# A change to a kernel

A Trainium2 kernel in raw Bass. Each change is traced through the code before it is run; then its result is given, and at the end why.

## The inputs

From the reference program:

~~~python
kernel_name = 'mk_vit_tower_postln_d2_tok_img512_r4_1fc5e0'
~~~

The reference program's inputs, by name, type and shape:

~~~text
x: float32 [32, 3, 96, 96]
L0_tok_W_main: float32 [64, 768]
L0_tok_b_main: float32 [64]
L0_tok_W_sx: float32 [16, 768]
L0_tok_b_sx: float32 [16]
L0_tok_W_sy: float32 [16, 768]
L0_tok_b_sy: float32 [16]
L0_tok_ln_g: float32 [128]
L0_tok_ln_b: float32 [128]
L0_attn_ke_w1: float32 [128, 128]
L0_attn_ke_b1: float32 [128]
L0_attn_ke_w2: float32 [128, 64]
L0_attn_ke_b2: float32 [64]
L0_attn_qe_w1: float32 [128, 128]
L0_attn_qe_b1: float32 [128]
L0_attn_qe_w2: float32 [128, 64]
L0_attn_qe_b2: float32 [64]
L0_attn_amp_w: float32 [128, 64]
L0_attn_amp_b: float32 [64]
L0_attn_v_w: float32 [128, 128]
L0_attn_v_b: float32 [128]
L0_attn_ln_g: float32 [128]
L0_attn_ln_b: float32 [128]
L0_attn_out_w: float32 [128, 128]
L0_attn_out_b: float32 [128]
L0_ffn_gamma: float32 [128]
L0_ffn_beta: float32 [128]
L0_ffn_Wd: float32 [64, 128, 128]
L0_ffn_spline_bases: float32 [64, 128, 16]
L0_ffn_spline_slopes: float32 [64, 128, 16]
L0_ffn_Wu: float32 [64, 128, 128]
L0_ffn_scale: float32 [64]
L1_attn_W_qkvb: float32 [1544, 128]
L1_attn_W_o: float32 [128, 512]
L1_attn_ln_g: float32 [128]
L1_attn_ln_b: float32 [128]
L1_ffn_gate_w: float32 [8, 128]
L1_ffn_w1: float32 [8, 512, 128]
L1_ffn_w2: float32 [8, 128, 512]
L1_ffn_w3: float32 [8, 512, 128]
L1_ffn_sw1: float32 [512, 128]
L1_ffn_sw2: float32 [128, 512]
~~~

## The kernel

This version passes the check below. Parts that the changes do not touch are left out, as marked.

~~~python
from contextlib import ExitStack
import concourse.bass as bass
from concourse import mybir
from concourse.alu_op_type import AluOpType as ALU
F32 = mybir.dt.float32
BF16 = mybir.dt.bfloat16
I32 = mybir.dt.int32
U8 = mybir.dt.uint8
ACT = mybir.ActivationFunctionType
X = mybir.AxisListType.X
D = 128
NIMG, NPATCH = 32, 36
TI = 11
PI = 3 * NPATCH
# ... lines 15 to 24 stand in the diff
E0, E1 = 64, 8
GRID = 16
NH, HD = 8, 64
# ... lines 28 to 30 left out
TILES4 = [(0, 4), (4, 8), (8, 11)]
TILES9 = [(0, 4), (4, 8), (8, 9)]
# ... lines 33 to 35 left out
ROWS = ["tok_g", "tok_b", "v_b", "out_b", "l1_g", "l1_b"]
# ... lines 37 to 43 left out
CAT, NCONST = places()
def vit_kernel(nc, A, out, stop=99, dbg=None):
    with ExitStack() as ctx:
        def sb(name, shape, dt=F32):
            return ctx.enter_context(nc.sbuf_tensor(name, shape, dt))
        cst = sb("cst", [128, NCONST])
        C = {n: cst[:, a:b] for n, (a, b) in CAT.items()}
        rows = sb("rows", [128, len(ROWS) * 128])
        R = {n: rows[:, i * 128:(i + 1) * 128] for i, n in enumerate(ROWS)}
# ... lines 53 to 60 stand in the diff
        regW = sb("regW", [128, 2 * E0 * 128])
        wd, wu = regW[:, 0:E0 * 128], regW[:, E0 * 128:]
        W1 = E1 * INNER
# ... lines 64 to 70 stand in the diff
        B = [sb(f"B{i}", [128, NI if i < 4 else N + 128]) for i in range(6)]
        HA = sb("HA", [128, TI, 128])
        HB = sb("HB", [128, TI, 128])
        stats = sb("stats", [128, TI, 6])
        mv = sb("mv", [128, TI, 2])
        rstd = sb("rstd", [128, TI])
        mhalf = sb("mhalf", [128, TI])
# ... lines 78 to 92 left out
        pos = sb("pos", [128, NT])
# ... lines 94 to 123 left out
        beta = sb("beta", [128, NT, NH])
# ... lines 125 to 131 left out
        ps = ctx.enter_context(nc.psum_tensor("ps", [128, 4096], F32))
        def bank(b, n=512, p=128):
            return ps[0:p, b * 512:b * 512 + n]
        S = {}
# ... lines 136 to 144 stand in the diff
             "accs_copied", "hn_ready", "posrow_ready")
        sems("tab_split", "tab_high", "tab_low", "tab_ps", "tab_used", "mask_ready", "mask_used", "hs_ready", "h2_ready", "h2T_ready", "rows_used")
        sems("qk_ps", "v_ps", "relu_done", "vb_done", "prod_done", "ft_ps", "ft_done", "gram_ps", "nt_done", "gram_used", "beta_ps", "beta_done", "xT_ps", "xT_done",
             "n_ps", "n_done", "w_done", "n2_ps", "n2_done", "a_ps", "a_done", "n4_done", "x_ps", "x8_done", "e_ps", "m_ps", "m_done", "masks_done", "grams_copied", "e_done",
             "d_done", "t_ps", "o_ps", "o_done", "ot_ps", "ot_done", "y_ps", "y_done", "l1_step", "rv_done", "scales_done")
        sems("h3_ready", "h3T_ready", "gate_ps", "s1_ps", "s1_used", "sh_ps", "up_ps", "silu_done", "up_used", "g_done",
             "y1_ps", "y1_copied", "ov_up_ready", "ov_down_ready", "ffn_wd_used", "h3T_ps", "top_ready", "wtop_exp", "es_copied")
        block = ctx.enter_context(nc.Block())
        count = {}
# ... lines 154 to 163 left out
        def post(ins, name):
            ins.then_inc(S[name], 1)
            count[name] = count.get(name, 0) + 1
# ... lines 167 to 177 stand in the diff
                   nt_done=4, grams_copied=4, masks_done=4, n_ps=2, n_done=2, w_done=2, n2_ps=2, n2_done=2, a_ps=2, a_done=2,
# ... lines 179 to 185 left out
        SHARED = [(i, *cg) for i, cg in enumerate([(c, g) for c in range(4) for g in range(2)] + [(c, 2) for c in range(4)])]
        def shared_bank(n):
            return (5 if n < 8 else 6) + n % 2
        def wait_tile(eng, j):
            return lambda name, c: eng.wait_ge(S[name], j * PER[name] + c)
        @block.sync
        def _(sp):
# ... lines 193 to 201 stand in the diff
            load(scale_row[:], A["scale"].partition_broadcast(128), "in_const")
            load(attw[:], A["attw"], "in_att")
            load(wd, A["wd"], "in_wd")
            load(wu, A["wu"], "in_wu")
# ... lines 206 to 212 stand in the diff
                sp.wait_ge(S["win_ps"], 2 * (HG + LG))
                for dst, n in ((w1, "w1"), (sw1, "sw1"), (sw2, "sw2")):
                    load(dst, A[n], "in_ffn")
                sp.wait_ge(S["y_done"], NT - 1)
                sp.wait_ge(S["v_ps"], NT)
                sp.wait_ge(S["masks_done"], 4 * NT)
                load(w3, A["w3"], "in_ffn2")
                load(w2, A["w2"], "in_ffn2")
            if stop < 5:
# ... lines 222 to 231 stand in the diff
                sp.dma_start(dbg[:, 0:N], HA[:, 0:NT, :].rearrange("p a b -> p (a b)")).then_inc(S["stored"], 16)
            elif stop == 4:
                sp.wait_ge(S["h3_ready"], NT)
                sp.dma_start(dbg[:, 0:N], HB[:, 0:NT, :].rearrange("p a b -> p (a b)")).then_inc(S["stored"], 16)
            else:
                sp.wait_ge(S["y_final"], NT)
                sp.dma_start(out, HA[:, 0:NT, :]).then_inc(S["stored"], 16)
            sp.wait_ge(S["stored"], 16)
# ... lines 240 to 349 stand in the diff
                    for i in range(j + 1):
# ... lines 351 to 364 left out
                for j in range(NT):
# ... lines 366 to 375 left out
                    if j == 6:
                        pe.wait_ge(S["pair_cols"], r + 1)
                        for c in range(2):
# ... lines 379 to 395 stand in the diff
                    pe.wait_ge(S["unsort_used"], n - 2)
# ... lines 397 to 657 left out
                return
# ... lines 659 to 666 stand in the diff
            def up(k):
# ... lines 668 to 705 left out
                unsort(1, i)
# ... lines 707 to 780 stand in the diff
            def posrow(r, o):
                act.wait_ge(S["rows_ps"], r + 1)
                post(nc.scalar.activation(B[3][:, 0:N], ps[:, o:o + N], ACT.Copy), "posrow_ready")
# ... lines 784 to 799 left out
            act.wait_ge(S["pairs_ready"], 1)
            post(nc.scalar.activation(B[4][:, 0:N].rearrange("p (g n) -> p g n", g=3),
                                      ps[:, 1536:3072].rearrange("p (g n) -> p g n", g=3)[:, :, 0:384], ACT.Identity,
                                      scale=Cc["gamma"], bias=Cc["beta"]), "sorted_ready")
# ... lines 804 to 860 left out
            def shared_up(n):
                _, c, g = SHARED[n]
# ... lines 863 to 878 left out
            for j in range(NT):
# ... lines 880 to 896 left out
                for h in range(2):
                    w("e_ps", h + 1)
                    nc.scalar.activation(first[:, 4 * h:4 * h + 4, :], bank(E_BANK[h], 256).rearrange("p (h e) -> p h e", h=4),
                                         ACT.Copy).then_inc(S["e_done"], 1)
# ... lines 901 to 916 left out
                nc.scalar.activation(outT, bank(OT_BANK), ACT.Copy).then_inc(S["ot_done"], 1)
# ... lines 918 to 921 left out
# ... lines 922 to 931 stand in the diff
# ... lines 932 to 957 left out
        def _(pool):
# ... lines 959 to 978 stand in the diff
            post(nc.gpsimd.tensor_tensor(tab_lo, tab[0:E0, :], tab_lo, ALU.subtract), "tab_split")
            pool.wait_ge(S["in_wd"], 16)
            pool.wait_ge(S["in_wu"], 16)
            pool.wait_ge(S["pairs_ready"], 1)
# ... lines 983 to 1000 left out
            def gram_masks(j, q):
# ... lines 1002 to 1005 left out
                nc.gpsimd.tensor_tensor(smm[j % 2][:, two, :], grams[:, q % 2, :, 128:256],
                                        C["maskS"].unsqueeze(1).to_broadcast([128, 2, 128]), ALU.mult).then_inc(S["masks_done"], 1)
            for j in range(NT + 2):
# ... lines 1009 to 1018 left out
                if j < NT:
# ... lines 1020 to 1022 left out
                    nc.gpsimd.tensor_tensor(hb[:, j % 2, :], HA[:, j, :], R["l1_b"], ALU.add).then_inc(S["hb_ready"], 1)
            if stop > 4:
                unsort(3 * NT)
        @block.vector
# ... lines 1027 to 1079 stand in the diff
                step(nc.vector.tensor_scalar(tmp, src, 0.0, times, ALU.is_gt, ALU.mult))
                step(nc.vector.tensor_scalar(src, src, 0.0, times, ALU.is_lt, ALU.mult))
                step(nc.vector.tensor_tensor(dst, tmp, src, ALU.subtract))
            sign(tsig8[:], tsum[:], srow[:], 8.0)
# ... lines 1084 to 1132 stand in the diff
            step(nc.vector.tensor_reduce(kmax[:], key[:], X, ALU.max))
            step(nc.vector.tensor_tensor(oh[:, :, 0, :], key[:], kmax[:].unsqueeze(2).to_broadcast([128, NT, E0]), ALU.is_equal))
# ... lines 1135 to 1179 left out
                done(dve, nc.vector.tensor_copy(ovx[0:1, :], ps[0:1, 512:512 + NOV]), "pairs_ready")
# ... lines 1181 to 1235 left out
            for g in range(1, GRID):
                m = masks[:, g % 2, :]
                dve.wait_ge(S["mask_ready"], g)
                for c in range(3):
# ... lines 1240 to 1243 left out
                    src = ps[:, o:o + 1024].rearrange("p (v n) -> p v n", v=2)[:, :, 0:384]
                    dst = picked[:, :, c * 384:(c + 1) * 384]
# ... lines 1246 to 1260 left out
            def own(ins):
# ... lines 1262 to 1404 left out
def pack(a):
# ... lines 1406 to 1433 stand in the diff
            "l1_g": a["L1_attn_ln_g"], "l1_b": a["L1_attn_ln_b"]}
    o["rows"] = np.concatenate([rows[n] for n in ROWS])
# ... lines 1436 to 1481 left out
def kernel(**inputs):
# ... lines 1483 to 1487 left out
    A = {k: nc.dram_tensor(f"in_{k}", v.shape, F32, kind="ExternalInput").ap() for k, v in packed.items()}
# ... lines 1489 to 1492 left out
~~~

## The check

Each version is built for the chip and then run in the instruction-level simulator with its race detector on. The run must end, and the outputs must be finite and agree with the reference within bounds. A version can fail by a data race, a semaphore race, a deadlock, NaN or inf, wrong values, a read of memory that it has not written, or a refusal by the build. The simulator fills memory that was never written with NaN and refuses most reads of bytes that still belong to an earlier tile. The race detector takes semaphore waits and drains, with what follows from them, as order. Queue order serves between TensorE's matmuls and transposes, except in the row-tile case below; on another engine it does not order a compute instruction's write after an earlier compute instruction's read, whatever the distance. It also counts as data races, when nothing orders them, two engines on one PSUM bank and 32-partition quadrant, reads included; two matmuls from different row tiles of one tiling mode into one bank and quadrant; and two Pool instructions in which different Q7 cores both read or both write the same 16 partitions, the cores being counted from each operand's start partition. A wait on an engine's compute instruction covers its earlier compute instructions. Most reads of SBUF or PSUM bytes last written under another tensor's name are refused, padding included.

## Change 1, to the kernel above

~~~diff
--- before.py
+++ after.py
@@ -15,10 +15,7 @@
 NI = TI * PI
 NT = 9
 N = NT * 128
-IMG = 12 * 12
-KF = 96
-NBLK = (NIMG + 1) * IMG
-CH = 396
+KC = 6
 EPS = 1e-5
 PI32 = 3.1415927410125732
 BELOW1 = 0.99999994
@@ -53,8 +50,8 @@
         scale_row = sb("scale_row", [128, E0])
         cols = sb("cols", [128, len(COLS)])
         Cc = {n: cols[:, i:i + 1] for i, n in enumerate(COLS)}
-        regA = sb("regA", [128, 2 * NBLK])
-        blocks = regA[0:KF, :].rearrange("p (k n) -> p k n", k=2)
+        regA = sb("regA", [128, 9504])
+        patches = regA[:, 0:KC * NI].rearrange("p (k n) -> p k n", k=KC)
         tab = regA[:, 0:4096]
         tab_hi = regA[:, 4096:6144].bitcast(BF16)
         tab_lo = regA[0:E0, 6144:8192].bitcast(BF16)
@@ -64,7 +61,7 @@
         w1, w3, w2 = regW[:, 0:W1], regW[:, W1:2 * W1], regW[:, 2 * W1:3 * W1]
         sw1, sw2 = regW[:, 3 * W1:3 * W1 + INNER], regW[:, 3 * W1 + INNER:3 * W1 + 2 * INNER]
         gate = sb("gate", [128, E1])
-        tokw = sb("tokw", [KF, 8 * 256])
+        tokw = sb("tokw", [128, KC * 256])
         attw = sb("attw", [128, 7 * 128])
         qkvw = sb("qkvw", [128, 3 * 512 + 8])
         wo = sb("wo", [128, 4 * 128])
@@ -136,9 +133,9 @@
         def sems(*names):
             for n in names:
                 S[n] = ctx.enter_context(nc.semaphore(n))
-        sems("in_const", "in_tok", "in_blocks0", "in_blocks1", "in_blocks2", "in_wd", "in_wu", "in_att", "in_tab", "in_qkv", "in_ffn", "in_ffn2", "stored")
+        sems("in_const", "in_tok", "in_patches0", "in_patches1", "in_patches2", "in_wd", "in_wu", "in_att", "in_tab", "in_qkv", "in_ffn", "in_ffn2", "stored")
         sems("dve_step", "act_step", "pool_step", "consts_made", "pads_zero", "var_ready", "rstd_ready")
-        sems("tok_ps", "tok_own", "tok_used", "h0_ready", "job_ps", "job_used", "z0_ready", "phase_held", "kq_ready", "score_ready",
+        sems("tok_ps", "tok_own", "tok_used", "h0_ready", "job_ps", "job_act", "job_dve", "z_abs", "ln_ready", "phase_abs", "phase_held", "sines", "kq_ready",
              "retr_ready", "h1_ready", "h1b_ready", "z1_ready", "dve_h1b", "tab_rest", "y_final", "sgT_ready", "sig_ready", "key_ps", "key_used")
         sems("oh_ready", "rank_ps", "cnt_ready", "start_ps", "route_cols", "rows_ps", "pair_cols", "late_ps", "slots_ready", "pairs_ps", "pairs_ready",
              "perm_made", "perm_used", "unperm_made", "unsort_ps", "unsort_used", "tile_var", "tile_rstd", "hb_ready", "twice_ready", "sorted_ps", "sorted_ready", "win_ps", "upper_ps", "win_copied", "upper_copied", "upper_ready", "merged", "u_ready", "cell_ready", "first_cells", "cells_free", "ov0_ready", "yT_ps",
@@ -167,11 +164,21 @@
         def done(eng, ins, name):
             post(ins, name)
             eng.wait_ge(S[name], count[name])
-        J = {}
-        jn = 0
-        for what in ["tokT", "h0T", "w1k", "w1q", "amp", "w2k", "w2q", "v", "score", "retr", "rnT", "att", "h1T", "h1B", "z1T"]:
-            J[what] = jn
-            jn += 3
+        JOBS = [("tokT", 0, "act"), ("tokT", 1, "act"), ("h0T", 0, "act"), ("w1k", 0, "act"), ("w1q", 0, "act"), ("tokT", 2, "act"),
+                ("amp", 0, "dve"), ("v", 0, "dve"), ("h0T", 1, "act"), ("w1k", 1, "act"), ("w1q", 1, "act"), ("amp", 1, "dve"),
+                ("v", 1, "dve"), ("h0T", 2, "act"), ("w1k", 2, "act"), ("w1q", 2, "act"), ("amp", 2, "dve"), ("v", 2, "dve")]
+        JOBS += [("w2k", g, "act") for g in range(3)] + [("w2q", g, "act") for g in range(3)]
+        JOBS += [("score", 0, "dve"), ("retr", 0, "dve"), ("score", 1, "dve"), ("retr", 1, "dve"), ("rnT", 0, "act"), ("att", 0, "dve"),
+                 ("score", 2, "dve"), ("retr", 2, "dve"), ("rnT", 1, "act"), ("att", 1, "dve"), ("rnT", 2, "act"), ("att", 2, "dve")]
+        JOBS += [(what, g, "act") for what in ("h1T", "h1B", "z1T") for g in range(3)]
+        JOB = {(what, g): n for n, (what, g, _) in enumerate(JOBS)}
+        def wait_used(eng, n):
+            mine = JOBS[n][2]
+            eng.wait_ge(S["job_" + mine], sum(j[2] == mine for j in JOBS[:n + 1]))
+        def wait_full(eng, what, g):
+            n = JOB[what, g]
+            eng.wait_ge(S["job_ps"], n + 1)
+            return job_bank(n)
         def job_bank(n):
             return ((n + 6) % 8) * 512
         PER = dict(qk_ps=1, v_ps=1, relu_done=1, vb_done=1, prod_done=1, ft_ps=8, ft_done=8, gram_ps=4,
@@ -193,9 +200,8 @@
             def load(dst, src, name):
                 sp.dma_start(dst, src).then_inc(S[name], 16)
             load(tokw[:], A["tokw"], "in_tok")
-            for c in range(3):
-                a, b = 11 * IMG * c, 11 * IMG * (c + 1)
-                load(blocks[:, :, a:b], A["blocks"][:, :, a:b], f"in_blocks{c}")
+            for g, (a, b) in enumerate(TILES4):
+                load(patches[:, :, a * PI:b * PI], A["patches"][:, :, a * PI:b * PI], f"in_patches{g}")
             load(rows[:], A["rows"].partition_broadcast(128), "in_const")
             load(cst[:], A["consts"], "in_const")
             load(cols[:], A["cols"], "in_const")
@@ -206,7 +212,7 @@
             load(qkvw[:], A["qkvw"], "in_qkv")
             load(wo[:], A["wo"], "in_qkv")
             load(gate[:], A["gate"], "in_qkv")
-            sp.wait_ge(S["tok_ps"], 3)
+            sp.wait_ge(S["tok_ps"], 6)
             load(tab[0:E0, :], A["tab"], "in_tab")
             load(tab[E0:128, :], A["tab"], "in_tab")
             if stop > 3:
@@ -222,10 +228,10 @@
                 for n, v in (("in_wd", 16), ("in_wu", 16), ("in_att", 16), ("in_tab", 32), ("in_qkv", 48)):
                     sp.wait_ge(S[n], v)
             if stop == 1:
-                sp.wait_ge(S["h0_ready"], 1)
+                sp.wait_ge(S["h0_ready"], 3)
                 sp.dma_start(dbg[0:PI, :], HA[0:PI, :, :].rearrange("p a b -> p (a b)")).then_inc(S["stored"], 16)
             elif stop == 2:
-                sp.wait_ge(S["h1b_ready"], 3)
+                wait_used(sp, JOB["h1B", 2])
                 sp.dma_start(dbg[:, 0:N], HB[:, 0:NT, :].rearrange("p a b -> p (a b)")).then_inc(S["stored"], 16)
             elif stop == 3:
                 sp.wait_ge(S["h2_ready"], NT)
@@ -240,110 +246,134 @@
         @block.tensor
         def _(pe):
             I = C["ident"]
-            pe.wait_ge(S["in_tok"], 16)
-            for c in range(3):
-                pe.wait_ge(S[f"in_blocks{c}"], 16)
-                n = 0
-                for y in range(2):
-                    for x in range(2):
-                        for k in range(2):
-                            v = blocks[:, k, c * 11 * IMG:(c + 1) * 11 * IMG]
-                            v = v.rearrange("p (m y j x) -> p y x m j", y=2, x=2, j=6)[:, y, x]
-                            for i in range(2):
-                                o = (2 * c + i) * 512
-                                last = nc.tensor.matmul(ps[:, o:o + CH], tokw[:, n * 256 + i * 128:n * 256 + i * 128 + 128], v,
-                                                        start=(n == 0), stop=(n == 7))
-                            n += 1
+            def tokenize(g, far):
+                a, b = TILES4[g]
+                w = (b - a) * PI
+                for k in range(KC):
+                    last = nc.tensor.matmul(ps[:, (2 * g + far) * 512:(2 * g + far) * 512 + w],
+                                            tokw[:, k * 256 + far * 128:k * 256 + far * 128 + 128],
+                                            patches[:, k, a * PI:b * PI], start=(k == 0), stop=(k == KC - 1))
                 post(last, "tok_ps")
-            def job(n):
+            def job(what, g):
+                n = JOB[what, g]
+                assert n == count.get("job_ps", 0)
                 if n >= 8:
-                    pe.wait_ge(S["job_used"], n - 7)
+                    wait_used(pe, n - 8)
+                elif n >= 6:
+                    pe.wait_ge(S["tok_used"], 3)
+                elif n >= 2:
+                    pe.wait_ge(S["tok_used"], 2)
                 return job_bank(n)
-            def tiles_T(what, src, p, groups, w):
-                for g, (a, b) in enumerate(groups):
-                    o = job(J[what] + g)
-                    for t in range(a, b):
-                        last = nc.tensor.transpose(ps[:, o + (t - a) * w:o + (t - a) * w + w], src[0:p, t, :], I[0:p, 0:p])
-                    post(last, "job_ps")
-            def columns(what, w, src, ready):
-                for g in range(3):
-                    o = job(J[what] + g)
-                    pe.wait_ge(S["job_used"], ready + g + 1)
-                    post(nc.tensor.matmul(ps[:, o:o + CH], w, src[:, g * CH:(g + 1) * CH], start=True, stop=True), "job_ps")
+            def tiles_T(what, g, src, p, groups, w):
+                a, b = groups[g]
+                o = job(what, g)
+                for t in range(a, b):
+                    last = nc.tensor.transpose(ps[:, o + (t - a) * w:o + (t - a) * w + w], src[0:p, t, :], I[0:p, 0:p])
+                post(last, "job_ps")
+            def columns(what, g, w, src):
+                a, b = TILES4[g]
+                o = job(what, g)
+                post(nc.tensor.matmul(ps[:, o:o + (b - a) * PI], w, src[:, a * PI:b * PI], start=True, stop=True), "job_ps")
+            def rows_of(what, g, left, right):
+                a, b = TILES4[g]
+                o = job(what, g)
+                for t in range(a, b):
+                    r = right(t)
+                    w = r.shape[-1]
+                    last = nc.tensor.matmul(ps[0:PI, o + (t - a) * w:o + (t - a + 1) * w], left(t), r, start=True, stop=True)
+                post(last, "job_ps")
+            def tile_of(buf, p=128):
+                return lambda t: buf[0:p, t * PI:(t + 1) * PI]
             def att_w(i):
                 return attw[:, i * 128:(i + 1) * 128]
-            pe.wait_ge(S["in_const"], 64)
-            pe.wait_ge(S["tok_used"], 3)
-            for g, (a, b) in enumerate(TILES4):
-                o = job(J["tokT"] + g)
+            def tokens_back(g):
+                pe.wait_ge(S["tok_used"], g + 1)
+                if g == 0:
+                    pe.wait_ge(S["in_const"], 64)
+                a, b = TILES4[g]
+                o = job("tokT", g)
                 for t in range(a, b):
                     last = nc.tensor.transpose(ps[0:PI, o + (t - a) * 128:o + (t - a) * 128 + 128],
                                                B[1][:, t * PI:(t + 1) * PI], I)
                 post(last, "job_ps")
+            def first_layers(g):
+                pe.wait_ge(S["h0_ready"], g + 1)
+                if g == 0:
+                    pe.wait_ge(S["in_att"], 16)
+                tiles_T("h0T", g, HA, PI, TILES4, PI)
+                wait_used(pe, JOB["h0T", g])
+                columns("w1k", g, att_w(0), B[0])
+                columns("w1q", g, att_w(1), B[0])
+            def amplitudes_values(g):
+                columns("amp", g, att_w(4), B[0])
+                rows_of("v", g, tile_of(B[0]), lambda t: att_w(5))
+            pe.wait_ge(S["in_tok"], 16)
+            for g in range(3):
+                pe.wait_ge(S[f"in_patches{g}"], 16)
+                tokenize(g, 0)
+                if g:
+                    tokens_back(g - 1)
+                tokenize(g, 1)
             if stop == 1:
+                tokens_back(2)
                 return
-            pe.wait_ge(S["h0_ready"], 1)
-            tiles_T("h0T", HA, PI, TILES4, PI)
-            pe.wait_ge(S["in_att"], 16)
-            columns("w1k", att_w(0), B[0], J["h0T"])
-            columns("w1q", att_w(1), B[0], J["h0T"])
-            columns("amp", att_w(4), B[0], J["h0T"])
-            columns("w2k", att_w(2), B[1], J["w1k"])
-            columns("w2q", att_w(3), B[2], J["w1q"])
-            for g, (a, b) in enumerate(TILES4):
-                o = job(J["v"] + g)
-                for t in range(a, b):
-                    last = nc.tensor.matmul(ps[0:PI, o + (t - a) * 128:o + (t - a) * 128 + 128],
-                                            B[0][:, t * PI:(t + 1) * PI], att_w(5), start=True, stop=True)
-                post(last, "job_ps")
-            pe.wait_ge(S["kq_ready"], 2)
-            for g, (a, b) in enumerate(TILES4):
-                o = job(J["score"] + g)
-                for t in range(a, b):
-                    last = nc.tensor.matmul(ps[0:PI, o + (t - a) * PI:o + (t - a) * PI + PI],
-                                            B[3][:, t * PI:(t + 1) * PI], B[4][:, t * PI:(t + 1) * PI],
-                                            start=True, stop=True)
-                post(last, "job_ps")
-            for g, (a, b) in enumerate(TILES4):
-                o = job(J["retr"] + g)
-                pe.wait_ge(S["score_ready"], g + 1)
-                if g == 0:
-                    pe.wait_ge(S["z0_ready"], 1)
-                for t in range(a, b):
-                    last = nc.tensor.matmul(ps[0:PI, o + (t - a) * 128:o + (t - a) * 128 + 128],
-                                            B[5][0:PI, t * PI:(t + 1) * PI], HB[0:PI, t, :], start=True, stop=True)
-                post(last, "job_ps")
-            pe.wait_ge(S["retr_ready"], 1)
-            tiles_T("rnT", HB, PI, TILES4, PI)
-            for g, (a, b) in enumerate(TILES4):
-                o = job(J["att"] + g)
-                if g == 0:
-                    pe.wait_ge(S["job_used"], J["rnT"] + 3)
-                for t in range(a, b):
-                    last = nc.tensor.matmul(ps[0:PI, o + (t - a) * 128:o + (t - a) * 128 + 128],
-                                            B[1][:, t * PI:(t + 1) * PI], att_w(6), start=True, stop=True)
-                post(last, "job_ps")
-            pe.wait_ge(S["h1_ready"], 1)
-            tiles_T("h1T", HA, PI, TILES4, PI)
-            for g, (a, b) in enumerate(TILES9):
-                o = job(J["h1B"] + g)
-                if g == 0:
-                    pe.wait_ge(S["job_used"], J["h1T"] + 3)
-                for t in range(a, b):
-                    last = nc.tensor.transpose(ps[:, o + (t - a) * 128:o + (t - a) * 128 + 128],
-                                               B[0][:, t * 128:(t + 1) * 128], I)
-                post(last, "job_ps")
+            first_layers(0)
+            tokens_back(2)
+            amplitudes_values(0)
+            first_layers(1)
+            amplitudes_values(1)
+            first_layers(2)
+            amplitudes_values(2)
+            for g in range(3):
+                wait_used(pe, JOB["w1k", g])
+                columns("w2k", g, att_w(2), B[1])
+            for g in range(3):
+                wait_used(pe, JOB["w1q", g])
+                columns("w2q", g, att_w(3), B[2])
+            def score(g):
+                pe.wait_ge(S["kq_ready"], g + 1)
+                rows_of("score", g, tile_of(B[3]), tile_of(B[4]))
+            def retrieve(g):
+                wait_used(pe, JOB["score", g])
+                wait_used(pe, JOB["v", g])
+                rows_of("retr", g, tile_of(B[5], PI), lambda t: HB[0:PI, t, :])
+            def out_layer(g):
+                pe.wait_ge(S["retr_ready"], g + 1)
+                tiles_T("rnT", g, HB, PI, TILES4, PI)
+                wait_used(pe, JOB["rnT", g])
+                rows_of("att", g, tile_of(B[1]), lambda t: att_w(6))
+            score(0)
+            retrieve(0)
+            score(1)
+            retrieve(1)
+            out_layer(0)
+            score(2)
+            retrieve(2)
+            out_layer(1)
+            out_layer(2)
+            for g in range(3):
+                pe.wait_ge(S["h1_ready"], g + 1)
+                tiles_T("h1T", g, HA, PI, TILES4, PI)
+            wait_used(pe, JOB["h1T", 2])
+            for g in range(3):
+                tiles_T("h1B", g, B[0][:, 0:N].rearrange("p (t n) -> p t n", n=128), 128, TILES9, 128)
             if stop == 2:
                 return
             pe.wait_ge(S["z1_ready"], 1)
-            tiles_T("z1T", HA, 128, TILES9, 128)
+            for g in range(3):
+                tiles_T("z1T", g, HA, 128, TILES9, 128)
             pe.wait_ge(S["sig_ready"], 1)
-            pe.wait_ge(S["job_used"], J["z1T"] + 3)
+            wait_used(pe, JOB["z1T", 2])
             for t in range(NT):
                 for i, w in enumerate((tsig8, csigb)):
                     last = nc.tensor.matmul(ps[:, t * E0:(t + 1) * E0], sgT[:, t * 128:(t + 1) * 128], w[:],
                                             start=(i == 0), stop=(i == 1))
             post(last, "key_ps")
+            def position_rows(o):
+                for j in range(NT):
+                    last = nc.tensor.matmul(ps[:, o + j * 128:o + (j + 1) * 128], pos[:, j:j + 1].to_broadcast([128, 128]),
+                                            I, start=True, stop=True)
+                post(last, "rows_ps")
             def route_and_sort(E, r, dup, src, meanwhile=lambda n: None):
                 pe.wait_ge(S["oh_ready"], r + 1)
                 for j in range(NT):
@@ -379,17 +409,15 @@
                             last = nc.tensor.matmul(ps[0:1, 512 + c * 128:512 + c * 128 + NOV], small[0:NOV, 9 + c:10 + c],
                                                     I[0:NOV, 0:NOV], start=True, stop=True)
                         post(last, "pairs_ps")
+                    if j == NT - 1 and r == 1:
+                        pe.wait_ge(S["pairs_ready"], 2)
+                        position_rows(0)
                     n = r * NT + j
                     pe.wait_ge(S["perm_made"], n + 1)
                     for g in range(3):
                         last = nc.tensor.matmul(ps[:, 1536 + g * 512:1536 + g * 512 + 384], src[:, j, :],
                                                 B[1 + j % 2][:, g * 384:(g + 1) * 384], start=(j == 0), stop=(j == NT - 1))
                     post(last, "perm_used")
-            def position_rows(o):
-                for j in range(NT):
-                    last = nc.tensor.matmul(ps[:, o + j * 128:o + (j + 1) * 128], pos[:, j:j + 1].to_broadcast([128, 128]),
-                                            I, start=True, stop=True)
-                post(last, "rows_ps")
             def unsort(r, i):
                 n = r * NT + i
                 if i >= 3:
@@ -659,8 +687,6 @@
             ffn_tokens_T(1)
             gate_logits(1)
             route_and_sort(E1, 1, 1, HB, shared_up)
-            pe.wait_ge(S["pairs_ready"], 2)
-            position_rows(0)
             pe.wait_ge(S["in_ffn2"], 32)
             pe.wait_ge(S["sorted_ready"], 2)
             pe.wait_ge(S["posrow_ready"], 2)
@@ -707,74 +733,73 @@
         @block.scalar
         def _(act):
             act.wait_ge(S["in_const"], 64)
-            for c in range(3):
-                act.wait_ge(S["tok_ps"], c + 1)
-                post(nc.scalar.activation(B[1][:, c * CH:(c + 1) * CH], ps[:, 2 * c * 512:2 * c * 512 + CH], ACT.Identity,
+            def own_channels(g):
+                a, b = TILES4[g]
+                act.wait_ge(S["tok_ps"], 2 * g + 2)
+                post(nc.scalar.activation(B[1][:, a * PI:b * PI], ps[:, 2 * g * 512:2 * g * 512 + (b - a) * PI], ACT.Identity,
                                           bias=Cc["tok_bias"]), "tok_own")
-            def consume(n):
-                act.wait_ge(S["job_ps"], n + 1)
-                return job_bank(n)
-            def columns(what, dst, func, **kw):
-                for g in range(3):
-                    o = consume(J[what] + g)
-                    post(nc.scalar.activation(dst[:, g * CH:(g + 1) * CH], ps[:, o:o + CH], func, **kw), "job_used")
-            for g, (a, b) in enumerate(TILES4):
-                o = consume(J["tokT"] + g)
+            def tokens_back(g):
+                a, b = TILES4[g]
+                o = wait_full(act, "tokT", g)
                 v = ps[0:PI, o:o + (b - a) * 128].rearrange("p (t q r e) -> p r t q e", q=4, r=2, e=16)
                 nc.scalar.activation(HA[0:PI, a:b, 0:64].rearrange("p t (q e) -> p t q e", e=16), v[:, 1], ACT.Copy)
-                post(nc.scalar.activation(HA[0:PI, a:b, 64:128].rearrange("p t (q e) -> p t q e", e=16), v[:, 0], ACT.Copy), "job_used")
+                post(nc.scalar.activation(HA[0:PI, a:b, 64:128].rearrange("p t (q e) -> p t q e", e=16), v[:, 0], ACT.Copy), "job_act")
+            def columns(what, g, dst, func, **kw):
+                a, b = TILES4[g]
+                o = wait_full(act, what, g)
+                post(nc.scalar.activation(dst[:, a * PI:b * PI], ps[:, o:o + (b - a) * PI], func, **kw), "job_act")
+            def first_layers(g):
+                columns("h0T", g, B[0], ACT.Copy)
+                columns("w1k", g, B[1], ACT.Gelu, bias=Cc["ke_b1"])
+                columns("w1q", g, B[2], ACT.Gelu, bias=Cc["qe_b1"])
+            own_channels(0)
+            own_channels(1)
+            tokens_back(0)
+            own_channels(2)
+            tokens_back(1)
             if stop == 1:
+                tokens_back(2)
                 return
-            for g, (a, b) in enumerate(TILES4):
-                o = consume(J["h0T"] + g)
-                post(nc.scalar.activation(B[0][:, a * PI:b * PI], ps[:, o:o + (b - a) * PI], ACT.Copy), "job_used")
-            columns("w1k", B[1], ACT.Gelu, bias=Cc["ke_b1"])
-            columns("w1q", B[2], ACT.Gelu, bias=Cc["qe_b1"])
-            columns("amp", B[5], ACT.Identity, bias=Cc["amp_b"])
-            columns("w2k", B[3], ACT.Tanh, bias=Cc["ke_b2"])
-            columns("w2q", B[4], ACT.Tanh, bias=Cc["qe_b2"])
-            for g, (a, b) in enumerate(TILES4):
-                o = consume(J["v"] + g)
-                post(nc.scalar.activation(HB[0:PI, a:b, :], ps[0:PI, o:o + (b - a) * 128].rearrange("p (t d) -> p t d", d=128),
-                                          ACT.Copy), "job_used")
-            act.wait_ge(S["job_used"], J["v"] + 3)
+            first_layers(0)
+            tokens_back(2)
+            first_layers(1)
+            first_layers(2)
+            wait_used(act, JOB["amp", 2])
+            act.wait_ge(S["job_ps"], JOB["v", 2] + 1)
+            done(act, nc.scalar.activation(B[0][:], B[5][:, 0:NI], ACT.Abs), "z_abs")
+            done(act, nc.scalar.activation(B[0][:], B[0][:], ACT.Exp, scale=-1.0), "z_abs")
+            post(nc.scalar.activation(B[0][:], B[0][:], ACT.Ln, bias=C["one"]), "ln_ready")
+            for what, dst, bias in (("w2k", B[3], "ke_b2"), ("w2q", B[4], "qe_b2")):
+                for g in range(3):
+                    columns(what, g, dst, ACT.Tanh, bias=Cc[bias])
+            wait_used(act, JOB["w2q", 2])
             for i in range(2):
-                done(act, nc.scalar.activation(B[3 + i][0:64, 0:NI], B[3 + i][0:64, 0:NI], ACT.Abs), "act_step")
-                act.wait_ge(S["phase_held"], i + 1)
-                done(act, nc.scalar.activation(B[3 + i][:, 0:NI], B[3 + i][:, 0:NI], ACT.Sin, bias=C["sin_bias"], scale=C["sin_scale"]), "act_step")
-            done(act, nc.scalar.activation(B[1][:], B[5][:, 0:NI], ACT.Abs), "act_step")
-            done(act, nc.scalar.activation(B[1][:], B[1][:], ACT.Exp, scale=-1.0), "act_step")
-            done(act, nc.scalar.activation(B[1][:], B[1][:], ACT.Ln, bias=C["one"]), "act_step")
-            assert count["act_step"] == 7
+                done(act, nc.scalar.activation(B[3 + i][0:64, 0:NI], B[3 + i][0:64, 0:NI], ACT.Abs), "phase_abs")
+            act.wait_ge(S["phase_held"], 2)
+            for a, b in TILES4:
+                for i in range(2):
+                    v = B[3 + i][:, a * PI:b * PI]
+                    post(nc.scalar.activation(v, v, ACT.Sin, bias=C["sin_bias"], scale=C["sin_scale"]), "sines")
             act.wait_ge(S["in_tab"], 32)
             nc.scalar.activation(tab_hi, tab, ACT.Copy).then_inc(S["tab_high"], 1)
-            for g, (a, b) in enumerate(TILES4):
-                o = consume(J["rnT"] + g)
-                if g == 0:
-                    act.wait_ge(S["job_used"], J["rnT"])
-                    act.wait_ge(S["kq_ready"], 2)
-                post(nc.scalar.activation(B[1][:, a * PI:b * PI], ps[:, o:o + (b - a) * PI], ACT.Identity,
-                                          scale=Cc["ln_g"], bias=Cc["ln_b"]), "job_used")
+            for g in range(3):
+                columns("rnT", g, B[1], ACT.Identity, scale=Cc["ln_g"], bias=Cc["ln_b"])
             view = B[0][:, 0:N].rearrange("p (q b) -> p b q", b=NIMG)
             for g, (a, b) in enumerate(TILES4):
-                o = consume(J["h1T"] + g)
-                if g == 0:
-                    act.wait_ge(S["job_used"], J["h1T"])
+                o = wait_full(act, "h1T", g)
                 n = min(3 * b, NIMG) - 3 * a
                 post(nc.scalar.activation(view[:, 3 * a:3 * a + n, :],
-                                          ps[:, o:o + n * NPATCH].rearrange("p (b q) -> p b q", q=NPATCH), ACT.Copy), "job_used")
+                                          ps[:, o:o + n * NPATCH].rearrange("p (b q) -> p b q", q=NPATCH), ACT.Copy), "job_act")
             for g, (a, b) in enumerate(TILES9):
-                o = consume(J["h1B"] + g)
-                last = nc.scalar.activation(HB[:, a:b, :], ps[:, o:o + (b - a) * 128].rearrange("p (t d) -> p t d", d=128), ACT.Copy)
-                post(last, "h1b_ready")
-            act.wait_ge(S["h1b_ready"], 3)
-            act.wait_ge(S["dve_h1b"], 1)
+                o = wait_full(act, "h1B", g)
+                post(nc.scalar.activation(HB[:, a:b, :], ps[:, o:o + (b - a) * 128].rearrange("p (t d) -> p t d", d=128), ACT.Copy),
+                     "job_act")
             if stop == 2:
                 return
             for g, (a, b) in enumerate(TILES9):
-                o = consume(J["z1T"] + g)
+                o = wait_full(act, "z1T", g)
                 post(nc.scalar.activation(sgT[:, a * 128:b * 128], ps[:, o:o + (b - a) * 128], ACT.Sign,
-                                          scale=Cc["gamma"], bias=Cc["beta"]), "job_used")
+                                          scale=Cc["gamma"], bias=Cc["beta"]), "job_act")
             act.wait_ge(S["tab_rest"], 1)
             nc.scalar.activation(tab_hi[E0:128, :], tab[E0:128, :], ACT.Copy)
             nc.scalar.activation(tab_lo, tab[0:E0, :], ACT.Copy).then_inc(S["tab_low"], 1)
@@ -922,10 +947,10 @@
             ffn_tokens_T(1)
             for n in range(8, 12):
                 shared_up(n)
+            posrow(1, 0)
             act.wait_ge(S["perm_used"], 2 * NT)
             post(nc.scalar.activation(B[4][:, 0:N].rearrange("p (g n) -> p g n", g=3),
                                       ps[:, 1536:3072].rearrange("p (g n) -> p g n", g=3)[:, :, 0:384], ACT.Copy), "sorted_ready")
-            posrow(1, 0)
             starts, places = [], []
             def silu(k):
                 act.wait_ge(S["up_ps"], k + 1)
@@ -959,20 +984,22 @@
             done(pool, nc.gpsimd.memset(mhalf[:], -0.5), "pool_step")
             nc.gpsimd.memset(zb[:], 0.0).then_inc(S["consts_made"], 1)
             nc.gpsimd.memset(oneb[:], 1.0).then_inc(S["consts_made"], 1)
-            def inv_sqrt(n, p, t):
+            def inv_sqrt(p, a, b):
+                n = count.get("rstd_ready", 0) + 1
                 pool.wait_ge(S["var_ready"], n)
-                post(nc.gpsimd.tensor_tensor(rstd[0:p, 0:t], rstd[0:p, 0:t], mhalf[0:p, 0:t], ALU.pow), "rstd_ready")
+                post(nc.gpsimd.tensor_tensor(rstd[0:p, a:b], rstd[0:p, a:b], mhalf[0:p, a:b], ALU.pow), "rstd_ready")
             nc.gpsimd.memset(B[4][:, NI:], 0.0).then_inc(S["pads_zero"], 1)
-            inv_sqrt(1, PI, TI)
+            for a, b in TILES4:
+                inv_sqrt(PI, a, b)
             if stop == 1:
                 return
-            pool.wait_ge(S["tok_ps"], 3)
+            pool.wait_ge(S["tok_ps"], 6)
             nc.gpsimd.memset(B5u, 0.0).then_inc(S["upper_ready"], 1)
-            inv_sqrt(2, PI, TI)
-            inv_sqrt(3, PI, TI)
+            for g in (0, 1, 0, 2, 1, 2):
+                inv_sqrt(PI, *TILES4[g])
             if stop == 2:
                 return
-            inv_sqrt(4, 128, NT)
+            inv_sqrt(128, 0, NT)
             pool.wait_ge(S["tab_high"], 1)
             nc.gpsimd.tensor_tensor(tab, tab, tab_hi, ALU.subtract).then_inc(S["tab_rest"], 1)
             pool.wait_ge(S["tab_low"], 1)
@@ -1027,53 +1054,66 @@
         def _(dve):
             def step(ins):
                 done(dve, ins, "dve_step")
-            def norm(src, dst, p, t, n, stats_done=False):
-                if not stats_done:
-                    for i in range(t):
-                        last = nc.vector.bn_stats(stats[0:p, i, :], src[0:p, i, :])
-                    step(last)
-                for i in range(t):
+            def norm(src, dst, p, a, b):
+                for i in range(a, b):
+                    last = nc.vector.bn_stats(stats[0:p, i, :], src[0:p, i, :])
+                step(last)
+                for i in range(a, b):
                     last = nc.vector.bn_aggr(mv[0:p, i, :], stats[0:p, i, :])
                 step(last)
-                post(nc.vector.tensor_scalar(rstd[0:p, 0:t], mv[0:p, 0:t, 1], EPS, None, ALU.add), "var_ready")
-                dve.wait_ge(S["rstd_ready"], n)
-                for i in range(t):
+                post(nc.vector.tensor_scalar(rstd[0:p, a:b], mv[0:p, a:b, 1], EPS, None, ALU.add), "var_ready")
+                dve.wait_ge(S["rstd_ready"], count["var_ready"])
+                for i in range(a, b):
                     last = nc.vector.tensor_scalar(dst[0:p, i, :], src[0:p, i, :], mv[0:p, i, 0:1], rstd[0:p, i:i + 1],
                                                    ALU.subtract, ALU.mult)
                 return last
             def over_tiles(row, p, t):
                 return row[0:p, :].unsqueeze(1).to_broadcast([p, t, 128])
-            def affine(buf, p, t, g, b, name):
-                step(nc.vector.tensor_tensor(buf[0:p, 0:t, :], buf[0:p, 0:t, :], over_tiles(g, p, t), ALU.mult))
-                done(dve, nc.vector.tensor_tensor(buf[0:p, 0:t, :], buf[0:p, 0:t, :], over_tiles(b, p, t), ALU.add), name)
             dve.wait_ge(S["in_const"], 64)
             nc.vector.tensor_copy(trib[:], C["triS"]).then_inc(S["consts_made"], 1)
-            for c in range(3):
-                dve.wait_ge(S["tok_own"], c + 1)
-                own = B[1][:, c * CH:(c + 1) * CH]
-                far = ps[:, (2 * c + 1) * 512:(2 * c + 1) * 512 + CH]
+            def shifted_channels(g):
+                a, b = TILES4[g]
+                dve.wait_ge(S["tok_own"], g + 1)
+                own = B[1][:, a * PI:b * PI]
+                far = ps[:, (2 * g + 1) * 512:(2 * g + 1) * 512 + (b - a) * PI]
                 for q in range(4):
                     p = slice(32 * q, 32 * q + 16)
                     if q < 2:
-                        a, b = own[p].rearrange("p (m j) -> p m j", j=6), far[p].rearrange("p (m j) -> p m j", j=6)
+                        x, y = own[p].rearrange("p (m j) -> p m j", j=6), far[p].rearrange("p (m j) -> p m j", j=6)
                     else:
-                        a, b = own[p].rearrange("p (b i) -> p b i", i=36), far[p].rearrange("p (b i) -> p b i", i=36)
+                        x, y = own[p].rearrange("p (b i) -> p b i", i=36), far[p].rearrange("p (b i) -> p b i", i=36)
                     s1 = 1 if q < 2 else 6
                     if q % 2 == 0:
-                        a, b = a[:, :, :-s1], b[:, :, s1:]
+                        x, y = x[:, :, :-s1], y[:, :, s1:]
                     else:
-                        a, b = a[:, :, s1:], b[:, :, :-s1]
-                    last = nc.vector.tensor_tensor(a, b, a, ALU.add)
+                        x, y = x[:, :, s1:], y[:, :, :-s1]
+                    last = nc.vector.tensor_tensor(x, y, x, ALU.add)
                 post(last, "tok_used")
-            dve.wait_ge(S["job_used"], J["tokT"] + 3)
-            step(norm(HA, HA, PI, TI, 1))
-            affine(HA, PI, TI, R["tok_g"], R["tok_b"], "h0_ready")
+            def token_norm(g):
+                a, b = TILES4[g]
+                wait_used(dve, JOB["tokT", g])
+                step(norm(HA, HA, PI, a, b))
+                h = HA[0:PI, a:b, :]
+                step(nc.vector.tensor_tensor(h, h, over_tiles(R["tok_g"], PI, b - a), ALU.mult))
+                post(nc.vector.tensor_tensor(h, h, over_tiles(R["tok_b"], PI, b - a), ALU.add), "h0_ready")
+            def amplitudes_values(g):
+                a, b = TILES4[g]
+                o = wait_full(dve, "amp", g)
+                post(nc.vector.tensor_scalar(B[5][:, a * PI:b * PI], ps[:, o:o + (b - a) * PI], Cc["amp_b"], None, ALU.add), "job_dve")
+                o = wait_full(dve, "v", g)
+                post(nc.vector.tensor_tensor(HB[0:PI, a:b, :], ps[0:PI, o:o + (b - a) * 128].rearrange("p (t d) -> p t d", d=128),
+                                             over_tiles(R["v_b"], PI, b - a), ALU.add), "job_dve")
+            shifted_channels(0)
+            shifted_channels(1)
+            token_norm(0)
+            shifted_channels(2)
+            token_norm(1)
+            token_norm(2)
             if stop == 1:
+                dve.wait_ge(S["h0_ready"], 3)
                 return
-            def phase(i):
-                dve.wait_ge(S["job_used"], J["w2k"] + 3 * i + 3)
-                b = B[3 + i]
-                done(dve, nc.vector.tensor_scalar(b[64:128, 0:NI], b[64:128, 0:NI], BELOW1, -BELOW1, ALU.min, ALU.max), "phase_held")
+            for g in range(3):
+                amplitudes_values(g)
             dve.wait_ge(S["in_wd"], 16)
             step(nc.vector.tensor_reduce(tsum[:], wd.rearrange("p (t h) -> p t h", h=128), X, ALU.add))
             def sign(dst, src, tmp, times):
@@ -1084,49 +1124,52 @@
             step(nc.vector.tensor_reduce(csum[:], tsig8[:].rearrange("p (c j) -> p c j", j=8), X, ALU.add))
             sign(small[:, 8:16], csum[:], small[:, 0:8], 8.0 * 4096.0)
             done(dve, nc.vector.tensor_copy(csigb[:].rearrange("p (c j) -> p c j", j=8), small[:, 8:16].unsqueeze(2).to_broadcast([128, 8, 8])), "sig_ready")
-            phase(0)
-            phase(1)
-            dve.wait_ge(S["act_step"], 7)
-            step(nc.vector.scalar_tensor_tensor(B[1][:], B[5][:, 0:NI], 0.0, B[1][:], ALU.max, ALU.add))
+            dve.wait_ge(S["ln_ready"], 1)
+            step(nc.vector.scalar_tensor_tensor(B[0][:], B[5][:, 0:NI], 0.0, B[0][:], ALU.max, ALU.add))
             for i in range(2):
-                done(dve, nc.vector.scalar_tensor_tensor(B[3 + i][:, 0:NI], B[1][:], 0.1, B[3 + i][:, 0:NI], ALU.add, ALU.mult), "kq_ready")
-            dve.wait_ge(S["job_used"], J["v"] + 3)
-            done(dve, nc.vector.tensor_tensor(HB[0:PI, :, :], HB[0:PI, :, :], over_tiles(R["v_b"], PI, TI), ALU.add), "z0_ready")
-            for g, (a, b) in enumerate(TILES4):
-                n = J["score"] + g
-                dve.wait_ge(S["job_ps"], n + 1)
-                o = job_bank(n)
-                done(dve, nc.vector.tensor_tensor(B[5][0:PI, a * PI:b * PI].rearrange("p (t l) -> p t l", l=PI),
-                                                  ps[0:PI, o:o + (b - a) * PI].rearrange("p (t l) -> p t l", l=PI),
-                                                  C["maskimg"][0:PI, :].unsqueeze(1).to_broadcast([PI, b - a, PI]), ALU.mult), "score_ready")
-                dve.sem_inc(S["job_used"], 1)
-            for g, (a, b) in enumerate(TILES4):
-                n = J["retr"] + g
-                dve.wait_ge(S["job_ps"], n + 1)
-                if g == 0:
-                    dve.wait_ge(S["job_ps"], J["retr"] + 3)
-                o = job_bank(n)
-                done(dve, nc.vector.tensor_scalar(HB[0:PI, a:b, :], ps[0:PI, o:o + (b - a) * 128].rearrange("p (t d) -> p t d", d=128),
-                                                  C["invnorm"][0:PI, :], None, ALU.mult), "dve_step")
-                dve.sem_inc(S["job_used"], 1)
-            done(dve, norm(HB, HB, PI, TI, 2), "retr_ready")
-            for g, (a, b) in enumerate(TILES4):
-                n = J["att"] + g
-                dve.wait_ge(S["job_ps"], n + 1)
-                o = job_bank(n)
-                step(nc.vector.scalar_tensor_tensor(HA[0:PI, a:b, :], HA[0:PI, a:b, :], 2.0,
-                                                    ps[0:PI, o:o + (b - a) * 128].rearrange("p (t d) -> p t d", d=128),
-                                                    ALU.mult, ALU.add))
-                dve.sem_inc(S["job_used"], 1)
-            step(nc.vector.tensor_tensor(HA[0:PI, :, :], HA[0:PI, :, :], over_tiles(R["out_b"], PI, TI), ALU.add))
-            done(dve, norm(HA, HA, PI, TI, 3), "h1_ready")
-            dve.wait_ge(S["h1b_ready"], 3)
-            dve.sem_inc(S["job_used"], 3)
-            dve.sem_inc(S["dve_h1b"], 1)
+                wait_used(dve, JOB["w2q" if i else "w2k", 2])
+                held = B[3 + i][64:128, 0:NI]
+                post(nc.vector.tensor_scalar(held, held, BELOW1, -BELOW1, ALU.min, ALU.max), "phase_held")
+            def keys_queries(g):
+                a, b = TILES4[g]
+                c = slice(a * PI, b * PI)
+                for i in range(2):
+                    dve.wait_ge(S["sines"], 2 * g + i + 1)
+                    last = nc.vector.scalar_tensor_tensor(B[3 + i][:, c], B[0][:, c], 0.1, B[3 + i][:, c], ALU.add, ALU.mult)
+                post(last, "kq_ready")
+            def retrieval(g):
+                a, b = TILES4[g]
+                o = wait_full(dve, "score", g)
+                post(nc.vector.tensor_tensor(B[5][0:PI, a * PI:b * PI].rearrange("p (t l) -> p t l", l=PI),
+                                             ps[0:PI, o:o + (b - a) * PI].rearrange("p (t l) -> p t l", l=PI),
+                                             C["maskimg"][0:PI, :].unsqueeze(1).to_broadcast([PI, b - a, PI]), ALU.mult), "job_dve")
+                o = wait_full(dve, "retr", g)
+                post(nc.vector.tensor_scalar(HB[0:PI, a:b, :], ps[0:PI, o:o + (b - a) * 128].rearrange("p (t d) -> p t d", d=128),
+                                             C["invnorm"][0:PI, :], None, ALU.mult), "job_dve")
+                wait_used(dve, JOB["retr", g])
+                post(norm(HB, HB, PI, a, b), "retr_ready")
+            def attention_out(g):
+                a, b = TILES4[g]
+                h = HA[0:PI, a:b, :]
+                o = wait_full(dve, "att", g)
+                post(nc.vector.scalar_tensor_tensor(h, h, 2.0, ps[0:PI, o:o + (b - a) * 128].rearrange("p (t d) -> p t d", d=128),
+                                                    ALU.mult, ALU.add), "job_dve")
+                wait_used(dve, JOB["att", g])
+                step(nc.vector.tensor_tensor(h, h, over_tiles(R["out_b"], PI, b - a), ALU.add))
+                post(norm(HA, HA, PI, a, b), "h1_ready")
+            keys_queries(0)
+            keys_queries(1)
+            keys_queries(2)
+            retrieval(0)
+            retrieval(1)
+            attention_out(0)
+            retrieval(2)
+            attention_out(1)
+            attention_out(2)
             if stop == 2:
                 return
-            dve.wait_ge(S["job_used"], J["h1T"] + 3)
-            done(dve, norm(HB, HA, 128, NT, 4), "z1_ready")
+            wait_used(dve, JOB["h1B", 2])
+            done(dve, norm(HB, HA, 128, 0, NT), "z1_ready")
             dve.wait_ge(S["key_ps"], 1)
             step(nc.vector.tensor_tensor(key[:], ps[:, 0:NT * E0].rearrange("p (t e) -> p t e", e=E0),
                                          C["keybias"].unsqueeze(1).to_broadcast([128, NT, E0]), ALU.add))
@@ -1406,28 +1449,27 @@
     import numpy as np
     f = np.float32
     o = {}
-    x = a["x"].reshape(NIMG, 3, 12, 8, 12, 2, 4)
-    v = np.zeros((3, 8, 4, 2, NIMG + 1, 12, 12), f)
-    v[:, :, :, :, :NIMG] = x.transpose(1, 3, 6, 5, 0, 2, 4)
-    o["blocks"] = v.reshape(KF, 2, NBLK)
-    def part(w, hy, hx, k):
-        w = w.reshape(-1, 3, 2, 8, 2, 2, 4)
-        return w[:, :, hy, :, hx, k, :].transpose(1, 2, 3, 0).reshape(KF, -1)
-    wm, wx, wy = a["L0_tok_W_main"], a["L0_tok_W_sx"], a["L0_tok_W_sy"]
-    tokw = np.zeros((KF, 8, 2, 4, 2, 16), f)
-    n = 0
-    for hy in range(2):
-        for hx in range(2):
-            for k in range(2):
-                own, far = tokw[:, n, 0], tokw[:, n, 1]
-                own[:, :, 1] = part(wm, hy, hx, k).reshape(KF, 4, 16)
-                own[:, 1 - hx, 0] = part(wx, hy, 1 - hx, k)
-                own[:, 3 - hy, 0] = part(wy, 1 - hy, hx, k)
-                far[:, hx, 0] = part(wx, hy, 1 - hx, k)
-                far[:, 2 + hy, 0] = part(wy, 1 - hy, hx, k)
-                n += 1
-    tokw = tokw.reshape(KF, -1)
-    o["tokw"] = tokw
+    def patch_pixels(v):
+        v = v.reshape(-1, 3, 2, 8, 2, 8).transpose(0, 2, 4, 1, 3, 5)
+        return v.reshape(len(v), 768)
+    def chunks(v):
+        return v.T.reshape(KC, 128, -1).transpose(1, 0, 2)
+    x = a["x"].reshape(NIMG, 3, 6, 16, 6, 16).transpose(0, 2, 4, 1, 3, 5).reshape(-1, 3, 16, 16)
+    v = np.zeros((NI, 768), f)
+    v[:NIMG * NPATCH] = patch_pixels(x)
+    o["patches"] = chunks(v)
+    wm, wx, wy = (a[n].reshape(-1, 3, 16, 16) for n in ("L0_tok_W_main", "L0_tok_W_sx", "L0_tok_W_sy"))
+    w = np.zeros((2, 4, 2, 16, 3, 16, 16), f)
+    w[0, :, 1] = wm.reshape(4, 16, 3, 16, 16)
+    w[0, 0, 0, ..., 8:] = wx[..., :8]
+    w[1, 0, 0, ..., :8] = wx[..., 8:]
+    w[0, 1, 0, ..., :8] = wx[..., 8:]
+    w[1, 1, 0, ..., 8:] = wx[..., :8]
+    w[0, 2, 0, :, :, 8:] = wy[:, :, :8]
+    w[1, 2, 0, :, :, :8] = wy[:, :, 8:]
+    w[0, 3, 0, :, :, :8] = wy[:, :, 8:]
+    w[1, 3, 0, :, :, 8:] = wy[:, :, :8]
+    o["tokw"] = chunks(patch_pixels(w)).reshape(128, -1)
     bm, bx, by = (a[n].reshape(-1, 16) for n in ("L0_tok_b_main", "L0_tok_b_sx", "L0_tok_b_sy"))
     bs = np.concatenate([bx, bx, by, by])
     rows = {"tok_g": a["L0_tok_ln_g"], "tok_b": a["L0_tok_ln_b"], "v_b": a["L0_attn_v_b"], "out_b": a["L0_attn_out_b"],
~~~

### Trace

1. The hunks, in order.
- Constants: `IMG/KF/NBLK/CH` go, `KC = 6` comes.
- `regA` stays 9504 columns; `patches` is a new view; `tokw` becomes [128, 1536].
- Semaphores: `job_used` splits into `job_act` and `job_dve`; `ln_ready`, `phase_abs`, `sines`, `z_abs`, `in_patches*` are new.
- `JOBS` gives an explicit order, bank (n+6)%8.
- sync: three patch loads; the `tab` load waits for `tok_ps` 6.
- tensor: tokenizing and attention are pipelined by group; `position_rows(0)` moves into round 1's sort.
- scalar: same pipeline; softplus moves from B[1] to B[0]; `posrow(1, 0)` moves up.
- gpsimd: `inv_sqrt` per group.
- vector: `norm` over tiles a:b; v, amp, retrieval and output by group.
- `pack`: new pixel and weight layout.

2. Packing. `patches` is [128, 6, 1188], 7128 of 9504 columns. `chunks(patch_pixels(w))` gives rows of 6*256 = 1536, column `k*256 + far*128 + ch`, which is what `tokenize` slices. Are the shifted halves right? Old `own[:, 1 - hx, 0] = part(wx, hy, 1 - hx, k)`: for hx=1, slot 0 on right pixels takes the left weights; new `w[0, 0, 0, ..., 8:] = wx[..., :8]` agrees. Old far at hy=0, slot 2 on upper pixels takes lower weights; new `w[1, 2, 0, :, :, :8] = wy[:, :, 8:]` agrees, and the other six match likewise. Pixels and weights go through one `patch_pixels`. Token order remains image, row, column, and group widths 432, 432, 324 are whole images (12, 12, 9), so shifts stay inside a group.

3. Tokenizer banks. `tokenize(g, far)` writes bank 2g+far, 0 to 5, at most 432 columns. Posts of `tok_ps`: (0,0)=1, (0,1)=2, (1,0)=3, (1,1)=4, (2,0)=5, (2,1)=6. ACT's `2 * g + 2` therefore covers both banks of a group. `tokens_back` jobs 0 and 1 use banks 6 and 7, unused so far. Jobs 2 to 5 use banks 0 to 3 behind `tok_used` 2; jobs 6 and 7 use banks 4 and 5 behind `tok_used` 3. The evacuations of those banks precede these counts.

4. Can the start deadlock? PE needs `tok_used` 1 before tokenize(1,1). ACT's own_channels(0) needs only `tok_ps` 2, and DVE follows. ACT then wants `tok_ps` 4, which PE gives after tokens_back(0). PE needs `tok_used` 2 for tokens_back(1), fed by own_channels(1). first_layers(0) needs `h0_ready` 1; token_norm(0) needs `job_act` 1, posted before own_channels(2). tokens_back(2) needs shifted_channels(2), which needs `tok_ps` 6, already posted. The chain is acyclic.

5. Job order. PE emits tokT0, tokT1, h0T0, w1k0, w1q0, tokT2, amp0, v0, h0T1 and so on; the assertion on `job_ps` holds. ACT's order is tokT0, tokT1, three layers, tokT2, layers 1 and 2: `job_act` 1 to 12 as `JOBS` counts. DVE's is amp/v three times (1 to 6), score0, retr0, score1, retr1, att0, score2, retr2, att1, att2 (7 to 15), equal to the list. Bank reuse: job 14 waits for amp0 (`job_dve` 1), job 32 for score0, job 44 for h1T0 (36). Each wait names the bank's previous owner, so no engine still reads it.

6. Does w1k overwrite B[1] before its transpose? w1k0 writes columns 0:432 after `job_ps` 4, beyond tokT0. tokT2 reads 864:1188, and w1k2 comes at job 14. Ordered by `job_ps`.

7. Softplus in B[0]. PE reads B[0] for amp and v; ACT first does `act.wait_ge(S["job_ps"], JOB["v", 2] + 1)` and `wait_used(act, JOB["amp", 2])`, covering B[5] too. Abs and Exp are each waited by `done`; Ln posts `ln_ready`, which DVE awaits and then steps its in-place sum. h1T rewrites B[0] only after PE's h1 jobs, behind `kq_ready` 3 through score(2). No read is left hanging.

8. Phases. ACT's Abs on rows 0:64 and DVE's clamp on 64:128 are disjoint, both after the tanh counts. Sin waits for both Abs (`done`) and `phase_held` 2. `sines` posts run (group, i), so 2g+i+1 names the right one, and one `kq_ready` post covers both products of a group because a wait covers earlier instructions.

9. B[5] and HB reuse. score writes B[5] after ACT's Abs (before `ln_ready`) and DVE's stepped read. retr overwrites HB's v after its `job_ps`, so the matmul has read it, and `wait_used(pe, JOB["v", g])` guarded that read.

10. `norm` without a closing wait: `post(norm(HB, HB, PI, a, b), "retr_ready")` leaves reads of mv and rstd open. Is group 0 rewritten unordered in attention_out(0)? retrieval(1) between them has two `step` waits and a wait on `rstd_ready`; attention_out also waits for its own `job_dve` and steps. For group 2, attention_out(1) intervenes. Queue order alone would not serve, but these waits on later DVE instructions do.

11. Pool's order `(0, 1, 0, 2, 1, 2)` against DVE: retr0, retr1, att0, retr2, att1, att2. Equal, after 0,1,2 for the tokens. `var_ready` and `rstd_ready` counts thus match, 9 before the 128-row norm.

12. Removed waits include `z0_ready`, `dve_h1b`, `h1b_ready`. HB's last readers before h1B writes are PE's rnT and DVE's norm, both behind `retr_ready` 3 and PE order. z1's norm waits for h1B2, which follows the h1T reads of HA. The key matmul waits for all of `job_act`, and every DVE-used bank was rewritten only after its wait.

13. The moved rows. At j = 8 of round 1 PE waits for `pairs_ready` 2, the same wait as before, then writes banks 0 to 2; sorting accumulates in 3 to 5, shared jobs 8 to 11 use 6 and 7. PE has already posted `pairs_ps` at j = 6, and perms through j = 7 are used, so the copy is not seen to need perm 8's use. ACT's B[3] write waits for `rows_ps` 2, after the pair values that hang on round 1's gate. The remaining B[3] readers and the DVE perm loop are left out.

14. Legality: each DVE operation has one PSUM input, starts at 0, 32, 64 or 96, and writes SBUF. `tokw` shrinks, so space is no issue. `tab` overwrites `patches` only after `tok_ps` 6.

15. Weighing: no fault shows in printed lines. The riskiest new access is the Abs into B[0], closed by the `JOB["v", 2] + 1` wait; the move of `position_rows` rests partly on unprinted lines. The forecast is a pass.

Verdict before the run: it passes the check (chance of passing: 80 in 100).

### Result

The version passed the check.

## Why change 1 passed

A near version failed with a data race:

~~~text
RaceCondition: Single-core race (core 0)
WRITE(B0) without proper synchronization with prior op READ(B0) which is PE instruction #76, but this WRITE is only synchronized with PE instructions through #75.
Prior Instruction I-189 :  PE Matmult wait:S[job_act]>=8 out=[dt.float32@ps_set+3584:[[4096, 108], [1, 128]]] in=[dt.float32@attw_set+640:[[896, 128], [1, 128]], dt.float32@B0_set+864:[[1188, 128], [1, 108]]] start_tensor_calc=True stop_tensor_calc=True tile_size=(128, 128) tile_position=(0, 0) 
[cut]
~~~

From that version to this one:

~~~diff
--- before.py
+++ after.py
@@ -766,4 +766,5 @@
             first_layers(2)
             wait_used(act, JOB["amp", 2])
+            act.wait_ge(S["job_ps"], JOB["v", 2] + 1)
             done(act, nc.scalar.activation(B[0][:], B[5][:, 0:NI], ACT.Abs), "z_abs")
             done(act, nc.scalar.activation(B[0][:], B[0][:], ACT.Exp, scale=-1.0), "z_abs")
~~~

The change moves the softplus scratch from `B[1]` to `B[0]`, and `B[0]` still feeds the amplitude and value matmuls. Before overwriting all of it, ScalarE issues `wait_used(act, JOB["amp", 2])`, which is `job_dve` 5. That proves the `amp` 2 matmul finished and DVE wrote `B[5]`. It says nothing of `v` 2, the next job on TensorE. The line `act.wait_ge(S["job_ps"], JOB["v", 2] + 1)` covers it: the job is number 17, so the wait is for 18.

The near version lacked only that line. Its message names PE instruction #76 as the reader: `attw_set+640` is `att_w(5)`, `B0_set+864` is the first tile of group 2, and offset 3584 is bank 7, the bank of job 17. The write was synchronized only through #75, likely the `amp` 2 matmul. The printed part of the message does not name the writer; it is likely the `Abs` into `B[0]`.

The rule comes from the message and from the check's terms: a write on one engine needs a wait that covers another engine's earlier read, as here. The Trainium skill's overview likewise says that engines synchronize only through semaphores. In the kernel before the change the scratch was `B[1]`, behind `act.wait_ge(S["job_used"], J["v"] + 3)`. The near version on a chip: not run.

The trace in hindsight. The forecast was right. Step 7 decided it: it quoted both waits ahead of the `Abs` and said that PE reads `B[0]` for `v`; step 15 named the same access as the riskiest.

Step 14 is false in "each DVE operation has one PSUM input": the clamp, the `norm` operations and the `keys_queries` products have none, so the true bound is at most one.

The other counts recompute: 12 `job_act` posts, then `job_dve` 7 to 15, and 9 `inv_sqrt` calls before the 128-row norm.

Step 13 rested partly on left-out lines for the readers of `B[3]` and for the DVE perm loop; the pass settles those doubts for the simulator only.

To carry over. When scratch is moved into a buffer that still feeds matmuls, list every job that reads it and check that the writer's wait reaches the last one in issue order, here `v` 2 and not `amp` 2.
